# Pairwise bilinear embedding interactions feeding a three-layer perceptron

A Trainium2 kernel in raw Bass, and a series of changes to it. Each change is traced through the code, then its result is given.

The kernel takes 16 tiles of 128 batch rows. For each tile Pool gathers 40 embeddings of 32 values into `emb[par]`, the scalar and vector engines split them into high and low parts, and the tensor engine transposes those into `stack_ps`, which the scalar engine copies to `x_stack`. In 36 steps per tile the tensor engine multiplies by `w_stack` into one half of `t_ps` and the vector engine multiplies the result by the partner embedding; the sums over 32 values come from identity matmuls in `sum_ps` for regions of kind "P" and from `tensor_reduce` for kind "D". The perceptron of the previous tile runs inside the steps of the current one, through the one-bank tensors `zt_ps` and `h_ps`. All order between engines comes from hand-written semaphores whose counts grow over the whole kernel.

## The inputs

The reference program's inputs, by name, type and shape:

~~~text
dense_ctx: float32 [2048, 16]
ids: int32 [2048, 40]
tbl_0: float32 [12500, 32]
tbl_1: float32 [1250, 32]
tbl_2: float32 [12500, 32]
tbl_3: float32 [125000, 32]
tbl_4: float32 [1000, 32]
tbl_5: float32 [1250, 32]
tbl_6: float32 [12500, 32]
tbl_7: float32 [1250, 32]
tbl_8: float32 [125000, 32]
tbl_9: float32 [1000, 32]
tbl_10: float32 [1000, 32]
tbl_11: float32 [12500, 32]
tbl_12: float32 [1250, 32]
tbl_13: float32 [12500, 32]
tbl_14: float32 [1000, 32]
tbl_15: float32 [1250, 32]
tbl_16: float32 [1000, 32]
tbl_17: float32 [125000, 32]
tbl_18: float32 [12500, 32]
tbl_19: float32 [12500, 32]
tbl_20: float32 [12500, 32]
tbl_21: float32 [1250, 32]
tbl_22: float32 [12500, 32]
tbl_23: float32 [1000, 32]
tbl_24: float32 [1250, 32]
tbl_25: float32 [1250, 32]
tbl_26: float32 [1250, 32]
tbl_27: float32 [1000, 32]
tbl_28: float32 [12500, 32]
tbl_29: float32 [12500, 32]
tbl_30: float32 [12500, 32]
tbl_31: float32 [12500, 32]
tbl_32: float32 [1000, 32]
tbl_33: float32 [1000, 32]
tbl_34: float32 [12500, 32]
tbl_35: float32 [1000, 32]
tbl_36: float32 [12500, 32]
tbl_37: float32 [1250, 32]
tbl_38: float32 [1000, 32]
tbl_39: float32 [1000, 32]
W_top1: float32 [796, 512]
b_top1: float32 [512]
W_top2: float32 [512, 256]
b_top2: float32 [256]
W_top3: float32 [256, 1]
L0_rec_bilinear_matrices: float32 [780, 32, 32]
~~~

## The kernel

This version passes the check below.

~~~python
from contextlib import ExitStack
import numpy as np
import concourse.bass as bass
from concourse import mybir
F32 = mybir.dt.float32
F32R = mybir.dt.float32r
I32 = mybir.dt.int32
ALU = mybir.AluOpType
ACT = mybir.ActivationFunctionType
AX = mybir.AxisListType
NF = 40
E = 32
B = 2048
P = 128
TILES = B // P
NPAIR = NF * (NF - 1) // 2
DENSE = 16
H1, H2 = 512, 256
DIN = NPAIR + DENSE
BANK = 512
RUN = BANK // E
GF = 4
NG = NF // GF
LF = 8
NL = NF // LF
KC = (DIN + P - 1) // P
KLAST = DIN - (KC - 1) * P
M1, M2 = H1 // P, H2 // P
DRING = 3
SRING = 4
class Region:
    def __init__(self, kind, b, j0=0, nj=0, diag=None):
        self.kind, self.b, self.j0, self.nj, self.diag = kind, b, j0, nj, diag
        self.ii = [2 * x for x in diag] if diag else [2 * b, 2 * b + 1]
        self.n = len(diag) if diag else 2 * nj
        self.js = [2 * x + 1 for x in diag] if diag else list(range(j0, j0 + nj))
        self.z = None
        self.block = None
    def pairs(self):
        if self.diag:
            return [(i, i + 1) for i in self.ii]
        return [(i, j) for i in self.ii for j in self.js]
def chunks(kind, b):
    total = NF - 2 - 2 * b
    k = -(-total // RUN)
    out, j = [], 2 * b + 2
    for c in range(k):
        nj = total // k + (c < total % k)
        out.append(Region(kind, b, j, nj))
        j += nj
    return out
class Plan:
    PROWS = 6
    BLOCKS = (4, 5, 3, 3)
    def __init__(self):
        p_regions = []
        for b in range(self.PROWS):
            p_regions += chunks("P", b)
        assert sum(self.BLOCKS) == len(p_regions)
        for k, r in zip([k for k, m in enumerate(self.BLOCKS) for _ in range(m)], p_regions):
            r.block = k
        nb = NF // 2
        d_regions = []
        for b in range(self.PROWS, nb - 1):
            d_regions += chunks("D", b)
        d_regions.insert(13, Region("D", None, diag=list(range(0, 6))))
        d_regions.insert(17, Region("D", None, diag=list(range(6, 13))))
        d_regions.append(Region("D", None, diag=list(range(13, 20))))
        steps, ip, idd = [], 0, 0
        while ip < len(p_regions) or idd < len(d_regions):
            if idd * len(p_regions) <= ip * len(d_regions) and idd < len(d_regions) or ip == len(p_regions):
                steps.append(d_regions[idd])
                idd += 1
            else:
                steps.append(p_regions[ip])
                ip += 1
        self.steps = steps
        self.ns = len(steps)
        self.nd = len(d_regions)
        self.nblk = len(self.BLOCKS)
        z = 0
        self.blk_z, self.blk_n, self.blk_first, self.blk_last = [], [], [], []
        for k in range(self.nblk):
            rs = [r for r in p_regions if r.block == k]
            self.blk_z.append(z)
            for r in rs:
                r.z = z
                z += r.n
            self.blk_n.append(z - self.blk_z[-1])
            self.blk_first.append(min(steps.index(r) for r in rs))
            self.blk_last.append(max(steps.index(r) for r in rs))
        for r in steps:
            if r.kind == "D":
                r.z = z
                z += r.n
        assert z == NPAIR
        self.pairs = [None] * NPAIR
        for r in steps:
            for k, pr in enumerate(r.pairs()):
                self.pairs[r.z + k] = pr
        assert sorted(self.pairs) == [(i, j) for i in range(NF) for j in range(i + 1, NF)]
        self.d_index = {s: k for k, s in enumerate(s for s, r in enumerate(steps) if r.kind == "D")}
        assert self.ns % 2 == 0 and self.nblk % 2 == 0 and self.nd % DRING == 0
        first = [min(s for s, r in enumerate(steps) if any(i // GF == g for i in r.ii)) for g in range(NG)]
        last = [max(s for s, r in enumerate(steps) if any(i // GF == g for i in r.ii)) for g in range(NG)]
        self.group_order = sorted(range(NG), key=lambda g: first[g])
        at, nxt = {}, 10 ** 9
        for g in reversed(self.group_order):
            at[g] = min(first[g] - self.LEAD, nxt - 2)
            nxt = at[g]
        self.tr_at, self.hi_at, self.lo_at, self.dup_at = {}, {}, {}, {}
        for q, g in enumerate(self.group_order):
            a = at[g]
            assert a + self.ns > last[g], (g, a, last[g])
            self.put(self.tr_at, a, (q, g))
            self.put(self.hi_at, a - 5, (q, g))
            self.put(self.lo_at, a - 4, (q, g))
            self.put(self.dup_at, a - 2, (q, g))
        self.sum_at = {}
        for k in range(self.nblk):
            a = self.blk_last[k] + 2
            b = (self.blk_last[k + 1] if k + 1 < self.nblk else self.ns + self.blk_last[0]) + 2
            n = b - a
            for x in range(n):
                lo, hi = E * x // n, E * (x + 1) // n
                if hi > lo:
                    self.put(self.sum_at, a + x, (k, lo, hi))
        self.sum_end = {k: s for s, v in self.sum_at.items() for (k, lo, hi), _ in v if hi == E}
        a = self.blk_last[0] + 4
        self.mlp_at = {a: [("zt", 0)], a + 2: [("zt", 1)]}
        for m in range(M1):
            self.mlp_at[a + 4 + 2 * m] = [("h1", (m, 0, 4))]
            self.mlp_at[a + 5 + 2 * m] = [("h1", (m, 4, KC))]
        self.mlp_at[a + 4 + 2 * M1 + 1] = [("h2", 0)]
        self.mlp_at[a + 4 + 2 * M1 + 2] = [("h2", 1)]
        self.mlp_at[a + 4 + 2 * M1 + 4] = [("y", 0)]
        assert max(self.mlp_at) < self.ns
        self.load_first = {}
        for k in range(NL):
            s = min(s for s, r in enumerate(steps) if any(j // LF == k for j in r.js))
            self.load_first.setdefault(s, []).append(k)
        self.load_last = []
        for k in range(NL):
            s = max(s for s, r in enumerate(steps) if any(j // LF == k for j in r.js))
            t = max(x + 1 for x, v in self.lo_at.items() for (q, g), dt in v
                    for x in [x - dt * self.ns] if g * GF // LF == k)
            self.load_last.append(max(s, t))
        assert max(self.load_last) < self.ns
    LEAD = 4
    def put(self, table, s, what):
        dt = -(s // self.ns)
        table.setdefault(s % self.ns, []).append((what, dt))
def build_tower(nc, args, out):
    plan = Plan()
    steps, ns, nd, nblk = plan.steps, plan.ns, plan.nd, plan.nblk
    nbmax = [max(plan.blk_n[k::2]) for k in range(2)]
    ndmax = max(r.n for r in steps if r.kind == "D")
    tables = [args[f"tbl_{f}"] for f in range(NF)]
    ids, dense = args["ids"], args["dense_ctx"]
    out_rows = out.rearrange("(t b) o -> t (o b)", b=P)
    with ExitStack() as ctx:
        def sb(name, shape, dt=F32):
            return ctx.enter_context(nc.sbuf_tensor(name, shape, dt))
        def psum(name, shape, dt=F32):
            return ctx.enter_context(nc.psum_tensor(name, shape, dt))
        def sem(name):
            return ctx.enter_context(nc.semaphore(name))
        w_stack = sb("w_stack", [P, NPAIR * E], F32R)
        x_stack = sb("x_stack", [P, NF * P], F32R)
        prod_blk = [sb(f"prod_blk{k}", [P, E, nbmax[k]]) for k in range(2)]
        prod_d = sb("prod_d", [P, DRING, ndmax * E])
        emb = [sb(f"emb{k}", [P, NF * E]) for k in range(2)]
        split = sb("split", [P, SRING, GF, 2, 2, E])
        idx = [sb(f"idx{k}", [P, NF], I32) for k in range(2)]
        z = [sb(f"z{k}", [P, DIN]) for k in range(2)]
        zt = sb("zt", [P, KC, P])
        h1t = sb("h1t", [P, M1, P])
        h2t = sb("h2t", [P, M2, P])
        y_row = sb("y_row", [1, P])
        w1 = sb("w1", [P, KC, H1])
        w2 = sb("w2", [P, M1, H2])
        w3 = sb("w3", [P, M2])
        b1 = sb("b1", [P, M1])
        b2 = sb("b2", [P, M2])
        ident = sb("ident", [P, P])
        t_ps = psum("t_ps", [P, 2, 2 * BANK])
        stack_ps = psum("stack_ps", [P, GF * P])
        sum_ps = psum("sum_ps", [P, BANK])
        zt_ps = psum("zt_ps", [P, BANK])
        h_ps = psum("h_ps", [P, BANK])
        w_staged = [sem(f"w_staged{k}") for k in range(2)]
        w_rounded = sem("w_rounded")
        w_split = sem("w_split")
        consts_in = sem("consts_in")
        idx_in = [sem(f"idx_in{k}") for k in range(2)]
        dense_in = [sem(f"dense_in{k}") for k in range(2)]
        gathered = [[sem(f"gathered{k}_{g}") for g in range(NL)] for k in range(2)]
        gather_may_start = sem("gather_may_start")
        hi_done = sem("hi_done")
        lo_done = sem("lo_done")
        dup_done = sem("dup_done")
        stack_tr = sem("stack_tr")
        stack_ready = sem("stack_ready")
        t_ready = sem("t_ready")
        prod_done = sem("prod_done")
        dsum_done = sem("dsum_done")
        bsum_done = sem("bsum_done")
        bsum_saved = sem("bsum_saved")
        zt_done = sem("zt_done")
        zt_saved = sem("zt_saved")
        h1_done = sem("h1_done")
        h1_saved = sem("h1_saved")
        h2_done = sem("h2_done")
        h2_saved = sem("h2_saved")
        y_done = sem("y_done")
        y_saved = sem("y_saved")
        y_stored = sem("y_stored")
        WCH = 8
        wcols = NPAIR * E // WCH
        assert wcols <= E * min(nbmax) and wcols * WCH == NPAIR * E
        stage = [b[:].rearrange("p e n -> p (e n)")[:, 0:wcols] for b in prod_blk]
        def emb_pairs(r, buf):
            if r.diag:
                a = emb[buf][:, :].rearrange("p (b two e) -> p b two e", two=2, e=E)
                return a[:, r.diag[0]:r.diag[-1] + 1, 1, :]
            a = emb[buf][:, r.j0 * E:(r.j0 + r.nj) * E].rearrange("p (o n e) -> p o n e", o=1, e=E)
            return a.to_broadcast([P, 2, r.nj, E])
        def t_pairs(r, s):
            if r.diag:
                return t_ps[:, s % 2, 0:r.n * E].rearrange("p (n e) -> p n e", e=E)
            a = t_ps[:, s % 2, :].rearrange("p (two n e) -> p two n e", two=2, e=E)
            return a[:, :, 0:r.nj, :]
        def q_slot(par, q):
            return ((par % 2) * NG + q) % SRING
        assert 2 * NG % SRING == 0
        def walk(engine, step):
            last = TILES // 2 - 1
            for s in range(ns):
                step(s, -1, 1, False, False, True)
            for par in range(2):
                for s in range(ns):
                    step(s, 0, par, par > 0, True, True)
            with engine.Fori(1, last) as n:
                for par in range(2):
                    for s in range(ns):
                        step(s, n, par, True, True, True)
            for par in range(2):
                for s in range(ns):
                    step(s, last, par, True, True, par == 0)
            for s in range(ns):
                step(s, last + 1, 0, True, False, False)
        block = ctx.enter_context(nc.Block())
        @block.sync
        def _(sp):
            def load_rows(n, par):
                t = 2 * n + par
                for g in range(NL):
                    if not (isinstance(n, int) and n == 0):
                        sp.wait_ge(gathered[par][g], n * (LF * 16))
                sp.dma_start(idx[par][:, :], ids[bass.ds(t * P, P), :]).then_inc(idx_in[par], 16)
                if not (isinstance(n, int) and n == 0):
                    sp.wait_ge(zt_done, n * 4 + (2 * par - 2))
                sp.dma_start(z[par][:, NPAIR:DIN], dense[bass.ds(t * P, P), :]).then_inc(dense_in[par], 16)
            load_rows(0, 0)
            load_rows(0, 1)
            for c in range(WCH):
                if c >= 2:
                    sp.wait_ge(w_split, c - 1)
                for q in range(4):
                    sp.dma_start(stage[c % 2][32 * q:32 * q + 32, :],
                                 args["w_bil"][:, c * wcols:(c + 1) * wcols]).then_inc(w_staged[c % 2], 16)
            sp.dma_start(w1[:, 0:KC - 1, :], args["w1"][0:(KC - 1) * P, :].rearrange("(k p) n -> p k n", p=P)
                         ).then_inc(consts_in, 16)
            sp.dma_start(w1[0:KLAST, KC - 1, :], args["w1"][(KC - 1) * P:DIN, :]).then_inc(consts_in, 16)
            sp.dma_start(w2[:, :, :], args["W_top2"].rearrange("(k p) n -> p k n", p=P)).then_inc(consts_in, 16)
            sp.dma_start(w3[:, :], args["w3"]).then_inc(consts_in, 16)
            sp.dma_start(b1[:, :], args["b1"]).then_inc(consts_in, 16)
            sp.dma_start(b2[:, :], args["b2"]).then_inc(consts_in, 16)
            with sp.Fori(1, TILES // 2) as n:
                load_rows(n, 0)
                load_rows(n, 1)
        @block.gpsimd
        def _(pool):
            def gather(n, par, first):
                pool.wait_ge(idx_in[par], n * 16 + 16)
                pool.sem_inc(gather_may_start, 1)
                for g in range(NL):
                    if not first:
                        pool.wait_ge(prod_done, n * (2 * ns) + ((par - 2) * ns + plan.load_last[g] + 1))
                        pool.sem_inc(gather_may_start, 1)
                    for f in range(LF * g, LF * g + LF):
                        pool.indirect_dma_start(
                            out=emb[par][:, f * E:(f + 1) * E], out_offset=None, in_=tables[f],
                            in_offset=bass.IndirectOffsetOnAxis(ap=idx[par][:, f:f + 1], axis=0),
                        ).then_inc(gathered[par][g], 16)
            gather(0, 0, True)
            gather(0, 1, True)
            with pool.Fori(1, TILES // 2) as n:
                gather(n, 0, False)
                gather(n, 1, False)
        @block.scalar
        def _(act):
            act.dma_start(ident[:, :], args["ident"]).then_inc(consts_in, 16)
            for c in range(WCH):
                act.wait_ge(w_staged[c % 2], 64 * (c // 2 + 1))
                act.copy(w_stack[:, c * wcols:(c + 1) * wcols], stage[c % 2]).then_inc(w_rounded, 1)
            def step(s, n, par, prev, this, nxt):
                live = {-1: prev, 0: this, 1: nxt}
                for (q, g), dt in plan.hi_at.get(s, []):
                    if not live[dt]:
                        continue
                    buf, turn = (par + dt) % 2, (par + dt) // 2
                    lg = g * GF // LF
                    act.wait_ge(gathered[buf][lg], n * (LF * 16) + (turn + 1) * (LF * 16))
                    k = (2 * n + par + dt) * NG + q
                    if not (isinstance(k, int) and k < SRING):
                        act.wait_ge(stack_tr, k - SRING + 1)
                    x = emb[buf][:, g * GF * E:(g + 1) * GF * E].rearrange("p (f o e) -> p f o e", o=1, e=E)
                    act.copy(split[:, q_slot(par + dt, q), :, :, 0, :].bitcast(F32R),
                             x.to_broadcast([P, GF, 2, E])).then_inc(hi_done, 1)
                for (q, g), dt in plan.dup_at.get(s, []):
                    if not live[dt]:
                        continue
                    act.wait_ge(lo_done, (2 * n + par + dt) * NG + (q + 1))
                    part = split[:, q_slot(par + dt, q), :, :, 1, :]
                    act.copy(part[:, :, 1, :], part[:, :, 0, :]).then_inc(dup_done, 1)
                for (q, g), dt in plan.tr_at.get(s, []):
                    if not live[dt]:
                        continue
                    act.wait_ge(stack_tr, (2 * n + par + dt) * NG + (q + 1))
                    act.copy(x_stack[:, g * GF * P:(g + 1) * GF * P], stack_ps[:, :]).then_inc(stack_ready, 1)
                for (k, lo, hi), dt in plan.sum_at.get(s, []):
                    if hi < E or not live[dt]:
                        continue
                    act.wait_ge(bsum_done, (2 * n + par + dt) * nblk + (k + 1))
                    a, m = plan.blk_z[k], plan.blk_n[k]
                    act.copy(z[(par + dt) % 2][:, a:a + m], sum_ps[:, 0:m]).then_inc(bsum_saved, 1)
                for what, part in plan.mlp_at.get(s, []):
                    if not prev:
                        continue
                    t = 2 * n + (par - 1)
                    if what == "zt" and part == 0:
                        act.wait_ge(zt_done, t * 2 + 1)
                        act.copy(zt[:, 0:4, :].rearrange("p k b -> p (k b)"), zt_ps[:, 0:4 * P]).then_inc(zt_saved, 1)
                    elif what == "zt":
                        act.wait_ge(zt_done, t * 2 + 2)
                        act.copy(zt[:, 4:KC - 1, :].rearrange("p k b -> p (k b)"),
                                 zt_ps[:, 0:(KC - 5) * P]).then_inc(zt_saved, 1)
                        act.copy(zt[0:KLAST, KC - 1, :], zt_ps[0:KLAST, (KC - 5) * P:(KC - 4) * P]).then_inc(zt_saved, 1)
                    elif what == "h1" and part == (M1 - 1, 4, KC):
                        act.wait_ge(h1_done, t + 1)
                        for m in range(M1):
                            act.activation(h1t[:, m, :], h_ps[:, m * P:(m + 1) * P], ACT.Relu,
                                           bias=b1[:, m:m + 1]).then_inc(h1_saved, 1)
                    elif what == "h2" and part == M2 - 1:
                        act.wait_ge(h2_done, t + 1)
                        for m in range(M2):
                            act.activation(h2t[:, m, :], zt_ps[:, m * P:(m + 1) * P], ACT.Relu,
                                           bias=b2[:, m:m + 1]).then_inc(h2_saved, 1)
                    elif what == "y":
                        act.wait_ge(y_done, t + 1)
                        if not (isinstance(t, int) and t == 0):
                            act.wait_ge(y_stored, t * 16)
                        act.copy(y_row[:, :], h_ps[0:1, 0:P]).then_inc(y_saved, 1)
                        act.wait_ge(y_saved, t + 1)
                        act.dma_start(out_rows[bass.ds(t, 1), :], y_row[:, :]).then_inc(y_stored, 16)
            walk(act, step)
            act.wait_ge(y_stored, 16 * TILES)
        @block.vector
        def _(dve):
            for c in range(WCH):
                dve.wait_ge(w_staged[c % 2], 64 * (c // 2 + 1))
                dve.wait_ge(w_rounded, c + 1)
                cols = w_stack[64:128, c * wcols:(c + 1) * wcols]
                dve.tensor_tensor(cols, stage[c % 2][64:128, :], cols.bitcast(F32), ALU.subtract).then_inc(w_split, 1)
            def step(s, n, par, prev, this, nxt):
                live = {-1: prev, 0: this, 1: nxt}
                t = 2 * n + par
                r = steps[s]
                if this:
                    for g in plan.load_first.get(s, []):
                        dve.wait_ge(gathered[par][g], n * (LF * 16) + LF * 16)
                    dve.wait_ge(t_ready, t * ns + (s + 1))
                    if r.kind == "P":
                        k = r.block
                        done = t * nblk + (k - 1)
                        if s == plan.blk_first[k] and not (isinstance(done, int) and done <= 0):
                            dve.wait_ge(bsum_done, done)
                        off = r.z - plan.blk_z[k]
                        dst = prod_blk[k % 2][:, :, off:off + r.n].rearrange("p e (two n) -> p two n e", two=2)
                        dve.tensor_tensor(dst, t_pairs(r, s), emb_pairs(r, par), ALU.mult).then_inc(prod_done, 1)
                    else:
                        k = plan.d_index[s]
                        done = t * nd + (k - DRING + 1)
                        if not (isinstance(done, int) and done <= 0):
                            dve.wait_ge(dsum_done, done)
                        dst = prod_d[:, k % DRING, 0:r.n * E]
                        if r.diag:
                            dst = dst.rearrange("p (n e) -> p n e", e=E)
                        else:
                            dst = dst.rearrange("p (two n e) -> p two n e", two=2, e=E)
                        dve.tensor_tensor(dst, t_pairs(r, s), emb_pairs(r, par), ALU.mult).then_inc(prod_done, 1)
                b, dt = (s - 1, 0) if s else (ns - 1, -1)
                if live[dt] and steps[b].kind == "D":
                    rb, k = steps[b], plan.d_index[b]
                    if k == 0 and not (isinstance(n, int) and t + dt < 2):
                        dve.wait_ge(zt_done, (t + dt) * 2 - 2)
                    dve.wait_ge(prod_done, (t + dt) * ns + (b + 1))
                    dve.tensor_reduce(z[(par + dt) % 2][:, rb.z:rb.z + rb.n],
                                      prod_d[:, k % DRING, 0:rb.n * E].rearrange("p (n e) -> p n e", e=E),
                                      AX.X, ALU.add).then_inc(dsum_done, 1)
                for (q, g), dt in plan.lo_at.get(s, []):
                    if not live[dt]:
                        continue
                    buf = (par + dt) % 2
                    dve.wait_ge(hi_done, (t + dt) * NG + (q + 1))
                    part = split[:, q_slot(par + dt, q), :, 0, :, :]
                    dve.tensor_tensor(part[:, :, 1, :],
                                      emb[buf][:, g * GF * E:(g + 1) * GF * E].rearrange("p (f e) -> p f e", e=E),
                                      part[:, :, 0, :], ALU.subtract).then_inc(lo_done, 1)
            walk(dve, step)
        @block.tensor
        def _(pe):
            pe.wait_ge(consts_in, 16 * 7)
            def step(s, n, par, prev, this, nxt):
                live = {-1: prev, 0: this, 1: nxt}
                t = 2 * n + par
                for (q, g), dt in plan.tr_at.get(s, []):
                    if not live[dt]:
                        continue
                    k = (t + dt) * NG + q
                    pe.wait_ge(dup_done, k + 1)
                    if not (isinstance(k, int) and k == 0):
                        pe.wait_ge(stack_ready, k)
                    for f in range(GF):
                        a = split[:, q_slot(par + dt, q), f, :, :, :].rearrange("p c h e -> p (c h e)")
                        m = pe.transpose(stack_ps[:, f * P:(f + 1) * P], a, ident[:, :])
                    m.then_inc(stack_tr, 1)
                if this:
                    r = steps[s]
                    if isinstance(n, int) and n == 0 and par == 0 and s == 0:
                        pe.wait_ge(w_split, WCH)
                    qmax = max(plan.group_order.index(i // GF) for i in r.ii)
                    pe.wait_ge(stack_ready, t * NG + (qmax + 1))
                    if not (isinstance(n, int) and t * ns + s < 2):
                        pe.wait_ge(prod_done, t * ns + (s - 1))
                    for x, i in enumerate(r.ii):
                        nj = 1 if r.diag else r.nj
                        col = (x if r.diag else 0) * E + (0 if r.diag else x) * BANK
                        m = pe.matmul(t_ps[:, s % 2, col:col + nj * E], x_stack[:, i * P:(i + 1) * P],
                                      w_stack[:, (r.z + x * nj) * E:(r.z + (x + 1) * nj) * E],
                                      start=True, stop=True)
                    m.then_inc(t_ready, 1)
                for (k, lo, hi), dt in plan.sum_at.get(s, []):
                    if not live[dt]:
                        continue
                    if lo == 0:
                        pe.wait_ge(prod_done, (t + dt) * ns + (plan.blk_last[k] + 1))
                        done = (t + dt) * nblk + k
                        if not (isinstance(done, int) and done <= 0):
                            pe.wait_ge(bsum_saved, done)
                    for e in range(lo, hi):
                        m = pe.matmul(sum_ps[:, 0:plan.blk_n[k]], ident[:, :], prod_blk[k % 2][:, e, 0:plan.blk_n[k]],
                                      start=(e == 0), stop=(e == E - 1))
                    if hi == E:
                        m.then_inc(bsum_done, 1)
                for what, part in plan.mlp_at.get(s, []):
                    if not prev:
                        continue
                    u = 2 * n + (par - 1)
                    q = (par - 1) % 2
                    if what == "zt":
                        if part == 0:
                            pe.wait_ge(dsum_done, u * nd + nd)
                            pe.wait_ge(bsum_saved, u * nblk + nblk)
                            pe.wait_ge(dense_in[q], n * 16 + ((par - 1) // 2) * 16 + 16)
                            if not (isinstance(n, int) and u == 0):
                                pe.wait_ge(h2_saved, u * M2)
                        else:
                            pe.wait_ge(zt_saved, u * 3 + 1)
                        for c in range(4) if part == 0 else range(4, KC):
                            w = P if c < KC - 1 else KLAST
                            m = pe.transpose(zt_ps[0:w, (c % 4) * P:(c % 4 + 1) * P], z[q][:, c * P:c * P + w],
                                             ident[:, :])
                        m.then_inc(zt_done, 1)
                    elif what == "h1":
                        j, lo, hi = part
                        if j == 0 and lo == 0:
                            pe.wait_ge(zt_saved, u * 3 + 3)
                            if not (isinstance(n, int) and u == 0):
                                pe.wait_ge(y_saved, u)
                        for c in range(lo, hi):
                            w = P if c < KC - 1 else KLAST
                            m = pe.matmul(h_ps[:, j * P:(j + 1) * P], w1[0:w, c, j * P:(j + 1) * P], zt[0:w, c, :],
                                          start=(c == 0), stop=(c == KC - 1))
                        if part == (M1 - 1, 4, KC):
                            m.then_inc(h1_done, 1)
                    elif what == "h2":
                        if part == 0:
                            pe.wait_ge(h1_saved, u * M1 + M1)
                        for c in range(M1):
                            m = pe.matmul(zt_ps[:, part * P:(part + 1) * P], w2[:, c, part * P:(part + 1) * P],
                                          h1t[:, c, :], start=(c == 0), stop=(c == M1 - 1))
                        if part == M2 - 1:
                            m.then_inc(h2_done, 1)
                    elif what == "y":
                        pe.wait_ge(h2_saved, u * M2 + M2)
                        for c in range(M2):
                            m = pe.matmul(h_ps[0:1, 0:P], w3[:, c:c + 1], h2t[:, c, :],
                                          start=(c == 0), stop=(c == M2 - 1))
                        m.then_inc(y_done, 1)
            walk(pe, step)
def kernel(**inputs):
    from concourse import bacc
    from concourse.bass_utils import run_bass_kernel_spmd
    plan = Plan()
    rows = [i * (2 * NF - i - 1) // 2 + (j - i - 1) for i, j in plan.pairs]
    w_top1 = np.asarray(inputs["W_top1"])
    w_bil = np.asarray(inputs["L0_rec_bilinear_matrices"])
    host = {
        "dense_ctx": np.asarray(inputs["dense_ctx"]),
        "ids": np.asarray(inputs["ids"]),
        "w_bil": np.ascontiguousarray(w_bil[rows].transpose(1, 0, 2).reshape(E, NPAIR * E)),
        "w1": np.ascontiguousarray(w_top1[rows + list(range(NPAIR, DIN))]),
        "W_top2": np.asarray(inputs["W_top2"]),
        "w3": np.ascontiguousarray(np.asarray(inputs["W_top3"]).reshape(M2, P).T),
        "b1": np.ascontiguousarray(np.asarray(inputs["b_top1"]).reshape(M1, P).T),
        "b2": np.ascontiguousarray(np.asarray(inputs["b_top2"]).reshape(M2, P).T),
        "ident": np.eye(P, dtype=np.float32),
    }
    for f in range(NF):
        host[f"tbl_{f}"] = np.asarray(inputs[f"tbl_{f}"])
    nc = bacc.Bacc("TRN2", target_bir_lowering=False, num_devices=1)
    arrays, args = {}, {}
    for name, a in host.items():
        a = np.ascontiguousarray(a)
        arrays[f"in_{name}"] = a
        args[name] = nc.dram_tensor(f"in_{name}", a.shape, mybir.dt.from_np(a.dtype), kind="ExternalInput").ap()
    out = nc.dram_tensor("out_y", (B, 1), F32, kind="ExternalOutput").ap()
    build_tower(nc, args, out)
    r = run_bass_kernel_spmd(nc, [arrays], core_ids=[0])
    return r.results[0]["out_y"]
~~~

## The check

Each version is built for the chip and then run in the instruction-level simulator with its race detector on. The run must end, and the outputs must be finite and agree with the reference within bounds. A version can fail by a data race (a PSUM bank conflict among them), a semaphore race, a deadlock, NaN or inf, wrong values, a read of memory that it has not written, or a refusal by the build. The simulator fills memory that was never written with NaN and refuses most reads of bytes that still belong to an earlier tile.

## Change 1, to the kernel above

~~~diff
--- before.py
+++ after.py
@@ -176,7 +176,7 @@
         zt = sb("zt", [P, KC, P])
         h1t = sb("h1t", [P, M1, P])
         h2t = sb("h2t", [P, M2, P])
-        y_row = sb("y_row", [1, P])
+        y_row = [sb(f"y_row{k}", [1, P]) for k in range(2)]
         w1 = sb("w1", [P, KC, H1])
         w2 = sb("w2", [P, M1, H2])
         w3 = sb("w3", [P, M2])
@@ -214,7 +214,7 @@
         h2_saved = sem("h2_saved")
         y_done = sem("y_done")
         y_saved = sem("y_saved")
-        y_stored = sem("y_stored")
+        y_stored = [sem(f"y_stored{k}") for k in range(2)]
         WCH = 8
         wcols = NPAIR * E // WCH
         assert wcols <= E * min(nbmax) and wcols * WCH == NPAIR * E
@@ -358,14 +358,17 @@
                             act.activation(h2t[:, m, :], zt_ps[:, m * P:(m + 1) * P], ACT.Relu,
                                            bias=b2[:, m:m + 1]).then_inc(h2_saved, 1)
                     elif what == "y":
+                        q = (par - 1) % 2
+                        turn = (par - 1) // 2
                         act.wait_ge(y_done, t + 1)
-                        if not (isinstance(t, int) and t == 0):
-                            act.wait_ge(y_stored, t * 16)
-                        act.copy(y_row[:, :], h_ps[0:1, 0:P]).then_inc(y_saved, 1)
+                        if not (isinstance(n, int) and n + turn <= 0):
+                            act.wait_ge(y_stored[q], n * 16 + turn * 16)
+                        act.copy(y_row[q][:, :], h_ps[0:1, 0:P]).then_inc(y_saved, 1)
                         act.wait_ge(y_saved, t + 1)
-                        act.dma_start(out_rows[bass.ds(t, 1), :], y_row[:, :]).then_inc(y_stored, 16)
+                        act.dma_start(out_rows[bass.ds(t, 1), :], y_row[q][:, :]).then_inc(y_stored[q], 16)
             walk(act, step)
-            act.wait_ge(y_stored, 16 * TILES)
+            for q in range(2):
+                act.wait_ge(y_stored[q], 16 * (TILES // 2))
         @block.vector
         def _(dve):
             for c in range(WCH):
~~~

The output row `y_row` and its semaphore `y_stored` each become a pair, chosen by the parity of the tile being stored. Two things are to be checked: whether the wait on `y_stored[q]` counts exactly the earlier stores from `y_row[q]` for both values of `par`, and whether the two final waits together cover every output store.

The store runs for tile `t = 2 * n + (par - 1)`. With `par` 1, `q` is 0, `turn` is 0 and `t` is `2n`; the earlier even tiles number `n`, and the wait asks `n * 16`. With `par` 0, `q` is 1, `turn` is -1 and `t` is `2n - 1`; the earlier odd tiles number `n - 1`, and the wait asks `n * 16 - 16`. The guard skips the wait for `n` 0, `par` 1, the first store from `y_row[0]`. At `n` 1, `par` 0 the wait asks 0, the first store from `y_row[1]`. Each semaphore thus has one store in flight, and its full count means that the row has been read before `act.copy` rewrites it. `act.wait_ge(y_saved, t + 1)` still puts the copy before its own DMA.

In `walk`, `par` 1 with `n` 0 to 7 stores tiles 0, 2, …, 14, and `par` 0 with `n` 1 to 8 stores tiles 1, 3, …, 15. That is eight stores per row, 128 on each semaphore, and the two final waits ask `16 * (TILES // 2)` = 128 each. All 16 stores are covered.

Verdict: it passes the check.

Result: the version passed the check.

## Change 2, on top of change 1

~~~diff
--- before.py
+++ after.py
@@ -347,16 +347,15 @@
                         act.copy(zt[:, 4:KC - 1, :].rearrange("p k b -> p (k b)"),
                                  zt_ps[:, 0:(KC - 5) * P]).then_inc(zt_saved, 1)
                         act.copy(zt[0:KLAST, KC - 1, :], zt_ps[0:KLAST, (KC - 5) * P:(KC - 4) * P]).then_inc(zt_saved, 1)
-                    elif what == "h1" and part == (M1 - 1, 4, KC):
-                        act.wait_ge(h1_done, t + 1)
-                        for m in range(M1):
-                            act.activation(h1t[:, m, :], h_ps[:, m * P:(m + 1) * P], ACT.Relu,
-                                           bias=b1[:, m:m + 1]).then_inc(h1_saved, 1)
-                    elif what == "h2" and part == M2 - 1:
-                        act.wait_ge(h2_done, t + 1)
-                        for m in range(M2):
-                            act.activation(h2t[:, m, :], zt_ps[:, m * P:(m + 1) * P], ACT.Relu,
-                                           bias=b2[:, m:m + 1]).then_inc(h2_saved, 1)
+                    elif what == "h1" and part[2] == KC:
+                        m = part[0]
+                        act.wait_ge(h1_done, t * M1 + (m + 1))
+                        act.activation(h1t[:, m, :], h_ps[:, m * P:(m + 1) * P], ACT.Relu,
+                                       bias=b1[:, m:m + 1]).then_inc(h1_saved, 1)
+                    elif what == "h2":
+                        act.wait_ge(h2_done, t * M2 + (part + 1))
+                        act.activation(h2t[:, part, :], zt_ps[:, part * P:(part + 1) * P], ACT.Relu,
+                                       bias=b2[:, part:part + 1]).then_inc(h2_saved, 1)
                     elif what == "y":
                         q = (par - 1) % 2
                         turn = (par - 1) // 2
@@ -496,7 +495,7 @@
                             w = P if c < KC - 1 else KLAST
                             m = pe.matmul(h_ps[:, j * P:(j + 1) * P], w1[0:w, c, j * P:(j + 1) * P], zt[0:w, c, :],
                                           start=(c == 0), stop=(c == KC - 1))
-                        if part == (M1 - 1, 4, KC):
+                        if hi == KC:
                             m.then_inc(h1_done, 1)
                     elif what == "h2":
                         if part == 0:
@@ -504,8 +503,7 @@
                         for c in range(M1):
                             m = pe.matmul(zt_ps[:, part * P:(part + 1) * P], w2[:, c, part * P:(part + 1) * P],
                                           h1t[:, c, :], start=(c == 0), stop=(c == M1 - 1))
-                        if part == M2 - 1:
-                            m.then_inc(h2_done, 1)
+                        m.then_inc(h2_done, 1)
                     elif what == "y":
                         pe.wait_ge(h2_saved, u * M2 + M2)
                         for c in range(M2):
~~~

The Relu copies now run one column block at a time, with `h1_done` and `h2_done` incremented once per block instead of once per tile. Two things are to be checked: whether the scalar waits match the per-block counts of `h1_done` and `h2_done` for every tile, and whether the scalar reads of `h_ps` and `zt_ps` never meet tensor writes to the same bank.

Per tile the tensor engine now raises `h1_done` at the four parts with `hi == KC` and `h2_done` at parts 0 and 1. The scalar waits ask `t * M1 + (m + 1)`, that is `4t + 1` to `4t + 4`, and `t * M2 + (part + 1)`, that is `2t + 1` and `2t + 2`. Each count is reached when the block to be read is complete, so the counts match.

`h_ps` is `[P, BANK]`, 512 fp32 values, one 2 KiB bank for all four blocks. `mlp_at` puts part `(0, 4, KC)` at step 17 and `(1, 0, 4)` at step 18. The tensor engine's waits at step 18 are met by scalar work of steps 15 and 16 and by the vector product of step 16, all free of the Relu at step 17; it first waits on `h1_saved` at step 25.

So matmuls into columns 128–255 can run while the scalar engine reads columns 0–127. The Trainium skill's page "PSUM — Partial Sum Buffer" states that two engines in one bank and quadrant collide even at disjoint columns. `zt_ps` has the same fault at steps 25 and 26, which come later.

Verdict: it fails with a data race.

Result: the version failed with a data race.

~~~text
PsumBankConflict: PSUM bank conflict (core 0): Activation READ(h_ps) and the earlier PE WRITE(h_ps) both use PSUM bank 7, partitions 0-31, and nothing orders them: the earlier instruction is PE instruction #362 and engine Activation is only synchronized with PE instructions through #349. Two engines may not access one 2048-byte PSUM bank within the same 32-partition quadrant at the same time, reads included and whether or not their bytes overlap (here partitions 0-127 on PE and 0-127 on Activation): the bank is one single-ported RAM per partition and the hardware does not arbitrate. On trn2 the NEFF runs to completion and NRT reports TRAINIUM_NC_ERROR_TYPE_PSUM_COLLISION (NRT_EXEC_COMPLETED_WITH_ERR, code 1004), a colliding read can return corrupted data and a colliding Activation or DVE write is mostly dropped; measured for every pairing of a PE write, an Activation read or write and a DVE read or write in one block, clean across quadrants and across banks. Order the two with a semaphore wait, or put them on different banks. (neuron-cc's scheduler fences such pairs, in a pass concourse does not run; Tile serializes the accesses to each PSUM bank.)
[cut]
~~~

## Change 3, on top of change 1

~~~diff
--- before.py
+++ after.py
@@ -496,7 +496,7 @@
                             w = P if c < KC - 1 else KLAST
                             m = pe.matmul(h_ps[:, j * P:(j + 1) * P], w1[0:w, c, j * P:(j + 1) * P], zt[0:w, c, :],
                                           start=(c == 0), stop=(c == KC - 1))
-                        if part == (M1 - 1, 4, KC):
+                        if hi == KC:
                             m.then_inc(h1_done, 1)
                     elif what == "h2":
                         if part == 0:
~~~

The tensor engine now increments `h1_done` after each finished column block of `h_ps`, while the scalar engine's wait stays at `t + 1`. Two things are to be checked: whether reaching `t + 1` on `h1_done` implies that all `M1` blocks of tile `t` are complete, and whether the Relu reads of `h_ps` stay apart from the tensor engine's matmuls into that bank.

`mlp_at` places the parts with `hi == KC` at steps 17, 19, 21 and 23, so `h1_done` now rises by four per tile. The scalar engine waits once per tile, at step 23, for `t + 1`. For tile 0 that is 1, which block 0 supplies at step 17; for tile 1 it is 2, which tile 0's second block already supplied. Reaching `t + 1` does not imply four complete blocks.

Before step 23 the scalar queue is also held by its `bsum_done` wait at step 21, where `sum_at` ends block 0. In that step the tensor engine issues the sum matmuls ahead of part `(2, 4, KC)`. The `lo_done` wait at step 22 covers vector work of step 20. Part `(2, 4, KC)` and both parts of block 3 therefore remain unordered with the first Relu.

`h_ps` is one 2 KiB bank. The Relu for `m` 0 reads columns 0–127 while matmuls write columns 256–511 on the same 128 partitions, and two engines collide in that bank. The Relus for `m` 2 and 3 could also read unfinished sums, but `m` 0 comes first in the queue and its own block is finished, so the bank conflict is met first.

Verdict: it fails with a data race.

Result: the version failed with a data race.

~~~text
PsumBankConflict: PSUM bank conflict (core 0): Activation READ(h_ps) and the earlier PE WRITE(h_ps) both use PSUM bank 7, partitions 0-31, and nothing orders them: the earlier instruction is PE instruction #389 and engine Activation is only synchronized with PE instructions through #387. Two engines may not access one 2048-byte PSUM bank within the same 32-partition quadrant at the same time, reads included and whether or not their bytes overlap (here partitions 0-127 on PE and 0-127 on Activation): the bank is one single-ported RAM per partition and the hardware does not arbitrate. On trn2 the NEFF runs to completion and NRT reports TRAINIUM_NC_ERROR_TYPE_PSUM_COLLISION (NRT_EXEC_COMPLETED_WITH_ERR, code 1004), a colliding read can return corrupted data and a colliding Activation or DVE write is mostly dropped; measured for every pairing of a PE write, an Activation read or write and a DVE read or write in one block, clean across quadrants and across banks. Order the two with a semaphore wait, or put them on different banks. (neuron-cc's scheduler fences such pairs, in a pass concourse does not run; Tile serializes the accesses to each PSUM bank.)
[cut]
~~~
